# A change to a kernel

A Trainium2 kernel in Tile for eight cores. Each change is traced through the code before it is run; then its result is given, and at the end why.

## The inputs

From the reference program:

~~~python
kernel_name = 'mk_decoder_postln_d1_seqx_r4_3d5645'
~~~

The reference program's inputs, by name, type and shape, before any split over the cores:

~~~text
x: bfloat16 [8, 512, 256]
ctx_768: bfloat16 [8, 512, 192]
L0_attn_Wq: bfloat16 [256, 512]
L0_attn_Wk: bfloat16 [256, 512]
L0_attn_Wv: bfloat16 [256, 512]
L0_attn_Wo: bfloat16 [512, 256]
L0_attn_bo: bfloat16 [256]
L0_xattn_Wq: bfloat16 [256, 256]
L0_xattn_Wk: bfloat16 [192, 256]
L0_xattn_Wv: bfloat16 [192, 256]
L0_xattn_Wo: bfloat16 [256, 256]
L0_xattn_bo: bfloat16 [256]
L0_ffn_U1: bfloat16 [256, 64]
L0_ffn_V1: bfloat16 [64, 1024]
L0_ffn_b1: bfloat16 [1024]
L0_ffn_U2: bfloat16 [1024, 64]
L0_ffn_V2: bfloat16 [64, 256]
L0_ffn_b2: bfloat16 [256]
~~~

## The kernel

This version passes the check below.

~~~python
import concourse.bass as bass
import concourse.tile as tile
from concourse import mybir
from concourse.libnrt import PhysicalAddress, get_dma_mask_from_physical, logical_to_physical_core_id
from concourse.masks import make_identity
BF = mybir.dt.bfloat16
F32 = mybir.dt.float32
ACT = mybir.ActivationFunctionType
ALU = mybir.AluOpType
AX = mybir.AxisListType
ENG = mybir.EngineType
BODY = (ENG.PE, ENG.Activation, ENG.DVE, ENG.Pool, ENG.SP)
def input_shard_spec():
    b = ("core_a", "core_b", "hbm")
    return {"x": (b, None, None), "ctx_768": (b, None, None)}
def kernel(tc, ins, outs):
    nc = tc.nc
    out = outs[0]
    mm = nc.tensor.matmul
    with (
        tc.tile_pool(name="w", bufs=1) as wp,
        tc.tile_pool(name="s", bufs=2) as sp,
        tc.tile_pool(name="ps", bufs=1, space=bass.MemoryType.PSUM) as ps,
    ):
        def W(shape, name, dt=BF):
            return wp.tile(shape, dt, name=name)
        def S(shape, name, dt=BF, bufs=2):
            return sp.tile(shape, dt, name=name, bufs=bufs)
        five = ps.tile([128, 5, 512], F32, name="five")
        turn = [0]
        def big():
            turn[0] ^= 2
            return five[:, turn[0]:turn[0] + 2, :]
        def mid(shape, name, dt=F32):
            return ps.tile(shape, dt, name=name, tag="mid", bufs=3)
        ones = W([128, 128], "ones")
        nc.vector.memset(ones[:], 1.0)
        wide = ones[:].unsqueeze(1).to_broadcast([128, 4, 128])
        sel = W([128, 2], "sel")
        nc.vector.memset(sel[:], 0.0)
        nc.vector.memset(sel[0:64, 0:1], 1.0)
        nc.vector.memset(sel[64:128, 1:2], 1.0)
        zrow = W([1, 128], "zrow")
        nc.vector.memset(zrow[:], 0.0)
        ct = W([128, 4, 128], "ct")
        nc.vector.memset(ct[:], 0.0)
        pTs = [W([65, 128], f"pT{i}") for i in range(2)]
        qss = [W([65, 128], f"qs{i}") for i in range(4)]
        for b in pTs + qss:
            nc.vector.memset(b[64:65, :], 1.0)
        every = [W([128, 8, 256], f"every{t}") for t in range(4)]
        y3 = [W([128, 256], f"y3_{t}") for t in range(4)]
        xn = W([128, 4, 256], "xn")
        nc.sync.dma_start(out=xn[:], in_=ins["x"][0].rearrange("(t p) d -> p t d", p=128))
        def load(name, shape, rearr, eng, **kw):
            t = W(shape, name)
            eng.dma_start(out=t[:], in_=ins[name].rearrange(rearr, **kw))
            return t
        wk = load("L0_attn_Wk", [128, 2, 512], "(c p) h -> p c h", nc.sync, p=128)
        wv = load("L0_attn_Wv", [128, 2, 512], "(c p) h -> p c h", nc.sync, p=128)
        wq = load("L0_attn_Wq", [128, 2, 512], "(c p) h -> p c h", nc.sync, p=128)
        cn = W([128, 4, 192], "cn")
        nc.sync.dma_start(out=cn[:], in_=ins["ctx_768"][0].rearrange("(p t) d -> p t d", p=128))
        xwk = load("L0_xattn_Wk", [96, 2, 256], "(c p) h -> p c h", nc.sync, p=96)
        wo = load("L0_attn_Wo", [128, 4, 256], "(c p) h -> p c h", nc.sync, p=128)
        xwv = load("L0_xattn_Wv", [96, 2, 256], "(c p) h -> p c h", nc.sync, p=96)
        xwq = load("L0_xattn_Wq", [128, 2, 256], "(c p) h -> p c h", nc.sync, p=128)
        bo = W([128, 2, 256], "bo")
        nc.sync.dma_start(out=bo[:, 0, :], in_=ins["L0_attn_bo"][None, :].to_broadcast([128, 256]))
        nc.sync.dma_start(out=bo[:, 1, :], in_=ins["L0_xattn_bo"][None, :].to_broadcast([128, 256]))
        ident = W([128, 128], "ident")
        make_identity(nc, ident[:])
        ident = ident[:]
        mhalf = W([128, 1], "mhalf", F32)
        scr = W([128, 1], "scr", F32)
        nc.gpsimd.memset(mhalf[:], -0.5)
        nc.gpsimd.memset(scr[:], 1.0)
        nc.gpsimd.tensor_tensor(scr[:], scr[:], mhalf[:], ALU.pow)
        va = W([128, 4, 16, 17], "va")
        nc.gpsimd.memset(va[:], 1.0)
        u1 = W([128, 2, 128], "u1")
        nc.gpsimd.memset(u1[:], 0.0)
        u2 = W([128, 8, 128], "u2")
        nc.gpsimd.memset(u2[:], 0.0)
        xb = W([128, 4, 256], "xb", F32)
        nc.gpsimd.tensor_tensor(xb[:], xn[:], bo[:, 0:1, :].to_broadcast([128, 4, 256]), ALU.add)
        xwo = load("L0_xattn_Wo", [128, 2, 256], "(c p) h -> p c h", nc.gpsimd, p=128)
        nc.gpsimd.dma_start(out=u1[:, :, 0:64], in_=ins["L0_ffn_U1"].rearrange("(c p) h -> p c h", p=128))
        nc.gpsimd.dma_start(out=u2[:, :, 0:64], in_=ins["L0_ffn_U2"].rearrange("(c p) h -> p c h", p=128))
        v1 = W([65, 1024], "v1")
        nc.gpsimd.dma_start(out=v1[0:64, :], in_=ins["L0_ffn_V1"][:, :])
        nc.gpsimd.dma_start(out=v1[64:65, :], in_=ins["L0_ffn_b1"][None, :])
        v2 = W([65, 256], "v2")
        nc.gpsimd.dma_start(out=v2[0:64, :], in_=ins["L0_ffn_V2"][:, :])
        nc.gpsimd.dma_start(out=v2[64:65, :], in_=ins["L0_ffn_b2"][None, :])
        with tc.collective(replica_groups=[list(range(8))], shared_outs=[e[:] for e in every], sems=4) as cc:
            def send(t):
                for arm in tc.SwitchCoreId([ENG.Pool, ENG.SP], n=128):
                    rank = arm.logical % 8
                    root = logical_to_physical_core_id(arm.logical - rank)
                    pa = PhysicalAddress.from_phys(root)
                    mask = get_dma_mask_from_physical(arm.pa.phys, root)
                    cc.remote_dma(
                        every[t][:, rank, :], y3[t][:], remote_sem=cc.sems[t],
                        pid=pa.pnc, routing_id=pa.rid, dma_engine_mask=mask,
                    )
                    if rank == 0:
                        senders = [logical_to_physical_core_id(arm.logical + r) for r in range(8)]
                        total = sum(get_dma_mask_from_physical(p, root).bit_count() for p in senders)
                        cc.wait_inc(cc.sems[t], total, acquire=[every[t][:]])
                        nc.sync.dma_start(
                            out=out[:, t * 128:(t + 1) * 128, :].rearrange("r p d -> p r d"), in_=every[t][:]
                        )
            with tc.manual_schedule(engines={ENG.PE, ENG.Activation, ENG.DVE, ENG.Pool}):
                def idle(n):
                    for _ in range(n):
                        p = mid([128, 4, 128], "warm")
                        mm(p[:], ones[:], wide, start=True, stop=True)
                idle(6)
                masks = W([128, 8], "masks", F32)
                nc.vector.tensor_reduce(masks[:], ident.rearrange("p (h d) -> p h d", h=8), AX.X, ALU.add)
                maskb = W([128, 8], "maskb")
                nc.vector.tensor_copy(maskb[:], masks[:])
                xT = W([128, 2, 512], "xT")
                expk = W([128, 4, 512], "expk")
                eq = W([128, 4, 512], "eq")
                v = W([128, 4, 512], "v")
                for t in range(4):
                    p = mid([128, 2, 128], "xTp", BF)
                    for c in range(2):
                        nc.tensor.transpose(p[:, c, :], xn[:, t, c * 128:(c + 1) * 128], ident)
                    dst = xT[:, :, t * 128:(t + 1) * 128]
                    if t % 2:
                        nc.scalar.copy(dst, p[:])
                    else:
                        nc.vector.tensor_copy(dst, p[:])
                for t in range(4):
                    p = mid([128, 512], "kp")
                    for c in range(2):
                        mm(p[:], xT[:, c, t * 128:(t + 1) * 128], wk[:, c, :], start=c == 0, stop=c == 1)
                    nc.scalar.activation(expk[:, t, :], p[:], ACT.Exp)
                for tt in range(2):
                    p = big()
                    for i in range(2):
                        t = 2 * tt + i
                        for c in range(2):
                            mm(p[:, i, :], xT[:, c, t * 128:(t + 1) * 128], wv[:, c, :], start=c == 0, stop=c == 1)
                    if tt:
                        nc.vector.tensor_copy(v[:, 2:4, :], p)
                    else:
                        nc.scalar.copy(v[:, 0:2, :], p)
                rk = W([128, 4], "rk", F32)
                def key_sums():
                    ksp = mid([128, 4], "ksp")
                    for j in range(4):
                        for t in range(4):
                            mm(ksp[:, j:j + 1], expk[:, t, j * 128:(j + 1) * 128], ones[:, 0:1], start=t == 0, stop=t == 3)
                    nc.vector.tensor_scalar(rk[:], ksp[:], 8.0, None, ALU.mult)
                    nc.vector.reciprocal(rk[:], rk[:])
                for j in range(4):
                    p = five[:, 4, :] if j == 3 else mid([128, 512], "qp")[:]
                    for c in range(2):
                        mm(p, wq[:, c, j * 128:(j + 1) * 128], xT[:, c, :], start=c == 0, stop=c == 1)
                    nc.scalar.activation(eq[:, j, :], p, ACT.Exp)
                key_sums()
                zr = W([128, 4, 8, 1], "zr")
                def contexts():
                    ctp = mid([128, 4, 128], "ctp")
                    for j in range(4):
                        for t in range(4):
                            sl = expk[:, t, j * 128:(j + 1) * 128]
                            mm(ctp[:, j, :], v[:, t, j * 128:(j + 1) * 128], sl, start=t == 0, stop=t == 3)
                    nc.vector.tensor_copy(ct[0:64, :, 0:64], ctp[0:64, :, 0:64])
                    nc.vector.tensor_copy(ct[64:128, :, 64:128], ctp[64:128, :, 64:128])
                def query_sums():
                    zp = mid([128, 4, 8], "zp")
                    for t in range(4):
                        for j in range(4):
                            mm(zp[:, t, 2 * j:2 * j + 2], eq[:, j, t * 128:(t + 1) * 128], sel[:], start=True, stop=True)
                    with nc.allow_low_precision("bf16 normaliser"):
                        nc.vector.reciprocal(zr[:, 0:2].rearrange("p t h o -> p t (h o)"), zp[:, 0:2])
                        nc.vector.reciprocal(zr[:, 2:4].rearrange("p t h o -> p t (h o)"), zp[:, 2:4])
                contexts()
                query_sums()
                qn = W([128, 4, 4, 128], "qn")
                def queries_mm(t):
                    p = mid([128, 4, 128], "rp")
                    for h in range(8):
                        half = slice(64 * (h % 2), 64 * (h % 2) + 64)
                        mm(p[half, h // 2, :], zr[:, t, h, :].to_broadcast([128, 64]), ident, start=True, stop=True)
                    return p
                def queries(t, p):
                    nc.vector.tensor_tensor(qn[:, t], eq[:, :, t * 128:(t + 1) * 128], p[:], ALU.mult)
                cT = W([96, 2, 512], "cT")
                kT = [W([128, 512], f"kT{c}") for c in range(2)]
                kz = [[W([128, 512], f"kz{g}_{c}") for c in range(2)] for g in range(8)]
                def keys():
                    p = big()
                    for c in range(2):
                        for d in range(2):
                            mm(p[:, c, :], xwk[:, d, c * 128:(c + 1) * 128], cT[:, d, :], start=d == 0, stop=d == 1)
                    for c in range(2):
                        nc.scalar.copy(kT[c][:], p[:, c, :])
                def spread(pair, c):
                    for g in (2 * pair, 2 * pair + 1):
                        nc.vector.tensor_scalar(kz[g][c][:], kT[c][:], masks[:, g:g + 1], None, ALU.mult)
                def values_mm(t):
                    p = mid([128, 16, 16], "vxp")
                    for d in range(2):
                        mm(p[:].rearrange("p h d -> p (h d)"), cT[:, d, t * 128:(t + 1) * 128], xwv[:, d, :], start=d == 0, stop=d == 1)
                    nc.scalar.copy(va[:, t, :, 0:16], p[:])
                def stats(yp):
                    st = S([128, 6], "st", F32, 3)
                    nc.vector.bn_stats(st[:], yp)
                    mv = S([128, 2], "mv", F32, 3)
                    nc.vector.bn_aggr(mv[:], st[:])
                    rs = S([128, 1], "rs", F32, 3)
                    ve = S([128, 1], "ve", F32, 3)
                    nc.vector.tensor_scalar(ve[:], mv[:, 1:2], 1e-5, None, ALU.add)
                    nc.gpsimd.tensor_tensor(rs[:], ve[:], mhalf[:], ALU.pow)
                    return mv, rs
                def norm(dst, yp, mv, rs):
                    nc.vector.tensor_scalar(dst, yp, mv[:, 0:1], rs[:], ALU.subtract, ALU.mult)
                def transpose256(dst, src):
                    p = mid([128, 2, 128], "tp", BF)
                    for c in range(2):
                        nc.tensor.transpose(p[:, c, :], src[:, c * 128:(c + 1) * 128], ident)
                    nc.vector.tensor_copy(dst, p[:])
                x1T = W([128, 4, 2, 128], "x1T")
                qT = W([128, 2, 512], "qT")
                cws = [W([128, 256], f"cw{j}") for j in range(4)]
                y1s, mvs, x1s, x1b = {}, {}, {}, {}
                def residual1():
                    yp = five[:, 4, 0:256]
                    mm(yp, ones[0:1, :], bo[0:1, 0, :], start=True, stop=False)
                    for c in range(2):
                        mm(yp[:, c * 128:(c + 1) * 128], xT[:, c, 0:128], ident, start=False, stop=False)
                    y1s[0] = yp
                def attend_mm(t):
                    if t:
                        y1s[t] = mid([128, 256], "yp")[:]
                    for j in range(4):
                        mm(y1s[t], qn[:, t, j, :], cws[j][:], start=t > 0 and j == 0, stop=j == 3)
                def attend_sum(t):
                    if t:
                        yp = y1s[t]
                        y1s[t] = S([128, 256], "y1", F32, 4)[:]
                        nc.vector.tensor_tensor(y1s[t], yp, xb[:, t, :], ALU.add)
                    mvs[t] = stats(y1s[t])
                def attend(t):
                    attend_mm(t)
                    attend_sum(t)
                def attend_norm(t):
                    x1s[t] = S([128, 256], "x1", BF, 4)
                    norm(x1s[t][:], y1s[t], *mvs[t])
                    x1b[t] = S([128, 256], "x1b", F32, 4)
                    nc.gpsimd.tensor_tensor(x1b[t][:], x1s[t][:], bo[:, 1, :], ALU.add)
                def prefix(t):
                    transpose256(x1T[:, t], x1s[t][:])
                    yield 2
                    p = mid([128, 2, 128], "qTp")
                    for c in range(2):
                        for d in range(2):
                            mm(p[:, c, :], xwq[:, d, c * 128:(c + 1) * 128], x1T[:, t, d, :], start=d == 0, stop=d == 1)
                    nc.vector.tensor_copy(qT[:, :, t * 128:(t + 1) * 128], p[:])
                    yield 1
                ops = {}
                def score(i, b, shift=None):
                    t, s = divmod(i, 8)
                    c, pair = divmod(s, 4)
                    p = five[:, (2 * i + b) % 5, :]
                    if shift is not None:
                        rows = shift[:].unsqueeze(1).to_broadcast([16, 4, 128])
                        mm(p.rearrange("p (m n) -> p m n", m=4), pick[:, 2 * s + b, :], rows, start=True, stop=False)
                    for mc in range(4):
                        ms = slice(mc * 128, (mc + 1) * 128)
                        mm(p[:, ms], kz[2 * pair + b][c][:, ms], qT[:, c, t * 128:(t + 1) * 128], start=shift is None, stop=shift is None or mc == 3)
                def expo(i):
                    P = S([128, 2, 512], "P", BF, 4)
                    lo = min(2 * i % 5, (2 * i + 1) % 5)
                    src = five[:, 0:5:4, :] if 2 * i % 5 == 4 else five[:, lo:lo + 2, :]
                    nc.scalar.activation(P[:], src, ACT.Exp, scale=0.25)
                    return P
                def weigh(i, P):
                    t, s = divmod(i, 8)
                    if s == 0:
                        ops[t] = mid([128, 16, 17], "op")
                    for b in range(2):
                        h = 2 * s + b
                        k = 1 - b if 2 * i % 5 == 4 else b
                        for mc in range(4):
                            mm(ops[t][:, h, :], P[:, k, mc * 128:(mc + 1) * 128], va[:, mc, h, :], start=mc == 0, stop=mc == 3)
                hs = [W([128, 1024], f"h{t}", F32) for t in range(3)]
                gs = [W([128, 1024], f"g{t}") for t in range(4)]
                x2s = [W([128, 256], f"x2_{t}") for t in range(4)]
                x2Ts = [W([128, 2, 128], f"x2T{t}") for t in range(4)]
                q2s, y3s = {}, {}
                def weighted(t):
                    rec = S([128, 16, 1], "rec", F32)
                    nc.vector.reciprocal(rec[:], ops[t][:, :, 16:17])
                    on = S([128, 256], "on")
                    nc.vector.tensor_tensor(on[:].rearrange("p (h d) -> p h d", h=16), ops[t][:, :, 0:16], rec[:].to_broadcast([128, 16, 16]), ALU.mult)
                    return on
                def suffix(t):
                    on = weighted(t)
                    yield 2
                    oT = S([128, 2, 128], "oT")
                    transpose256(oT[:], on[:])
                    yield 1
                    yp = mid([128, 256], "y2p")
                    for c in range(2):
                        mm(yp[:], oT[:, c, :], xwo[:, c, :], start=c == 0, stop=c == 1)
                    y2 = S([128, 256], "y2", F32)
                    nc.vector.tensor_tensor(y2[:], yp[:], x1b[t][:], ALU.add)
                    st = stats(y2[:])
                    yield 4
                    norm(x2s[t][:], y2[:], *st)
                    yield 2
                    transpose256(x2Ts[t][:], x2s[t][:])
                    yield 2
                    pp = mid([128, 128], "pp")
                    for c in range(2):
                        mm(pp[:], u1[:, c, :], x2Ts[t][:, c, :], start=c == 0, stop=c == 1)
                    pT = pTs[t % 2]
                    nc.vector.tensor_copy(pT[0:64, :], pp[0:64, :])
                    yield 2
                    for half in range(2):
                        hp = mid([128, 512], "hp")
                        for f in range(4):
                            mm(hp[:, f * 128:(f + 1) * 128], v1[:, (4 * half + f) * 128:(4 * half + f + 1) * 128], pT[:], start=True, stop=True)
                        nc.vector.tensor_copy(hs[t][:, half * 512:(half + 1) * 512], hp[:])
                        yield 1
                def gate(t):
                    nc.scalar.activation(gs[t][:], hs[t][:], ACT.Gelu_apprx_tanh)
                def narrow_mm(t, fs):
                    for f in fs:
                        mm(q2s[t][:], u2[:, f, :], gs[t][:, f * 128:(f + 1) * 128], start=f == 0, stop=f == 7)
                def narrow(t):
                    q2s[t] = mid([128, 128], "fq")
                    narrow_mm(t, range(8))
                def residual3(t, yp):
                    mm(yp, zrow[:], bo[0:1, 1, :], start=True, stop=False)
                    for c in range(2):
                        mm(yp[:, c * 128:(c + 1) * 128], x2Ts[t][:, c, :], ident, start=False, stop=False)
                    y3s[t] = yp
                def widen(t):
                    mm(y3s[t], qss[t][:], v2[:], start=False, stop=True)
                def finish(t):
                    norm(y3[t][:], y3s[t], *mvs[t])
                chk = W([128, 128], "chk", F32)
                ok = W([128, 164], "ok")
                bad = W([1, 1], "bad", mybir.dt.int32)
                top = W([128, 36], "top")
                ksq = [W([128, 512], f"ksq{c}") for c in range(2)]
                def check_keys():
                    p = mid([128, 8, 8], "kk")
                    for c in range(2):
                        for m in range(4):
                            mm(p[:, 4 * c + m, :], ksq[c][:, m * 128:(m + 1) * 128], maskb[:], start=True, stop=True)
                    nc.vector.tensor_copy(chk[:, 0:64], p[:].rearrange("p a b -> p (a b)"))
                qsqs = [W([128, 2, 128], f"qsq{t}") for t in range(4)]
                def squares(src, dst):
                    for a, b in zip(src, dst):
                        nc.gpsimd.tensor_tensor(b[:], a[:], a[:], ALU.mult)
                def square_queries(t):
                    sl = qT[:, :, t * 128:(t + 1) * 128]
                    nc.gpsimd.tensor_tensor(qsqs[t][:], sl, sl, ALU.mult)
                def check_queries(ts):
                    p = mid([128, 3, 2, 8], "qq")
                    for k, t in enumerate(ts):
                        for c in range(2):
                            mm(p[:, k, c, :], qsqs[t][:, c, :], maskb[:], start=True, stop=True)
                    n = len(ts)
                    dst = chk[:, 64 + 16 * ts[0]:64 + 16 * (ts[0] + n)]
                    nc.vector.tensor_copy(dst, p[:, 0:n].rearrange("p k a b -> p (k a b)"))
                def check_sums():
                    for val, a, n in ((rk[:], 0, 4), (zr[:].rearrange("p t h o -> p (t h o)"), 4, 32)):
                        nc.gpsimd.tensor_scalar(top[:, a:a + n], val, 1e25, None, ALU.is_le)
                        nc.gpsimd.tensor_scalar(ok[:, a:a + n], val, 1e-30, None, ALU.is_ge)
                    nc.gpsimd.tensor_tensor(ok[:, 0:36], ok[:, 0:36], top[:], ALU.mult)
                def check_all():
                    nc.gpsimd.tensor_scalar(ok[:, 36:164], chk[:], 289.0, None, ALU.is_le)
                def verdict():
                    p = mid([1, 164], "cnt")
                    mm(p[:], ones[:, 0:1], ok[:], start=True, stop=True)
                    cnt = W([1, 1], "cnt", F32)
                    nc.vector.tensor_reduce(cnt[:], p[:], AX.X, ALU.add)
                    nc.vector.tensor_scalar(bad[:], cnt[:], 128 * 164 - 0.5, None, ALU.is_lt)
                pick = W([16, 16, 128], "pick")
                pick2 = W([8, 8, 64], "pick2")
                nkT = W([4, 128], "nkT")
                nkB = W([4, 4, 128], "nkB")
                nqT = W([8, 512], "nqT")
                def negT(dst, mx, n):
                    neg = S([128, 16], "neg")
                    nc.vector.tensor_scalar(neg[:, 0:n], mx, -1.0, None, ALU.mult)
                    p = mid([16, 128], "negp", BF)
                    nc.tensor.transpose(p[0:n, :], neg[:, 0:n], ident)
                    nc.vector.tensor_copy(dst, p[0:n, :])
                def shifted():
                    nc.vector.tensor_copy(pick[:], ident[0:16, 0:16].unsqueeze(2).to_broadcast([16, 16, 128]))
                    nc.vector.tensor_copy(pick2[:], ident[0:8, 0:8].unsqueeze(2).to_broadcast([8, 8, 64]))
                    kmx = S([128, 4], "kmx", F32)
                    for j in range(4):
                        p = mid([128, 512], "kp")
                        for c in range(2):
                            mm(p[:], wk[:, c, j * 128:(j + 1) * 128], xT[:, c, :], start=c == 0, stop=c == 1)
                        nc.vector.tensor_reduce(kmx[:, j:j + 1], p[:], AX.X, ALU.max)
                    negT(nkT[:], kmx[:], 4)
                    diag = ident[0:4, 0:4].unsqueeze(2).to_broadcast([4, 4, 128])
                    nc.vector.tensor_tensor(nkB[:], nkT[:].unsqueeze(1).to_broadcast([4, 4, 128]), diag, ALU.mult)
                    for t in range(4):
                        ts = slice(t * 128, (t + 1) * 128)
                        p = mid([128, 512], "kp")
                        mm(p[:], ones[0:4, :], nkB[:].rearrange("k j p -> k (j p)"), start=True, stop=False)
                        for c in range(2):
                            mm(p[:], xT[:, c, ts], wk[:, c, :], start=False, stop=c == 1)
                        nc.scalar.activation(expk[:, t, :], p[:], ACT.Exp)
                        p = mid([128, 512], "qp")
                        for c in range(2):
                            mm(p[:], xT[:, c, ts], wq[:, c, :], start=c == 0, stop=c == 1)
                        qmx = S([128, 8], "qmx", F32)
                        nc.vector.tensor_reduce(qmx[:], p[:].rearrange("p (h d) -> p h d", h=8), AX.X, ALU.max)
                        negT(nqT[:, ts], qmx[:], 8)
                    for j in range(4):
                        p = mid([128, 512], "qp")
                        mm(p[:], pick2[:, 2 * j:2 * j + 2, :].rearrange("p h d -> p (h d)"), nqT[:], start=True, stop=False)
                        for c in range(2):
                            mm(p[:], wq[:, c, j * 128:(j + 1) * 128], xT[:, c, :], start=False, stop=c == 1)
                        nc.scalar.activation(eq[:, j, :], p[:], ACT.Exp)
                    key_sums()
                    contexts()
                    query_sums()
                    for j in range(4):
                        p = mid([128, 256], "cwp")
                        mm(p[:], ct[:, j, :], wo[:, j, :], start=True, stop=True)
                        nc.vector.tensor_scalar(cws[j][:], p[:], rk[:, j:j + 1], None, ALU.mult)
                    residual1()
                    for t in range(4):
                        queries(t, queries_mm(t))
                        attend(t)
                        attend_norm(t)
                        for _ in prefix(t):
                            pass
                        smx = S([128, 16], "smx", F32)
                        for s in range(8):
                            c, pair = divmod(s, 4)
                            p = big()
                            for b in range(2):
                                mm(p[:, b, :], qT[:, c, t * 128:(t + 1) * 128], kz[2 * pair + b][c][:], start=True, stop=True)
                            nc.vector.tensor_reduce(smx[:, 2 * s:2 * s + 2], p, AX.X, ALU.max)
                        shift = S([16, 128], "shift")
                        negT(shift[:], smx[:], 16)
                        for i in range(8 * t, 8 * t + 8):
                            for b in range(2):
                                score(i, b, shift)
                            weigh(i, expo(i))
                        if t < 3:
                            for _ in suffix(t):
                                pass
                work = []
                clock = [0]
                def advance():
                    for item in reversed(list(work)):
                        if item[1] <= clock[0]:
                            n = next(item[0], None)
                            if n is None:
                                work.remove(item)
                            else:
                                item[1] = clock[0] + n
                    clock[0] += 1
                pt = mid([96, 2, 512], "cTp", BF)
                for c in range(2):
                    for t in range(4):
                        nc.tensor.transpose(pt[:, c, t * 128:(t + 1) * 128], cn[:, t, c * 96:(c + 1) * 96], ident)
                p = big()
                p3 = mid([128, 256], "cwp3")
                for j in range(4):
                    dst = p3[:] if j == 3 else p[:, j // 2, (j % 2) * 256:(j % 2 + 1) * 256]
                    mm(dst, ct[:, j, :], wo[:, j, :], start=True, stop=True)
                r0 = queries_mm(0)
                for j in range(3):
                    nc.scalar.mul(cws[j][:], p[:, j // 2, (j % 2) * 256:(j % 2 + 1) * 256], rk[:, j:j + 1])
                nc.vector.tensor_scalar(cws[3][:], p3[:], rk[:, 3:4], None, ALU.mult)
                queries(0, r0)
                residual1()
                attend_mm(0)
                nc.vector.tensor_copy(cT[:], pt[:])
                keys()
                attend_sum(0)
                r1 = queries_mm(1)
                queries(1, r1)
                for t in range(2):
                    values_mm(t)
                attend_norm(0)
                squares(kT, ksq)
                spread(0, 0)
                attend_mm(1)
                pre = prefix(0)
                next(pre)
                values_mm(2)
                spread(1, 0)
                next(pre)
                values_mm(3)
                spread(2, 0)
                spread(3, 0)
                for i in range(2):
                    for b in range(2):
                        score(i, b)
                score(2, 0)
                flag = []
                steps = {
                    0: lambda: (spread(0, 1), attend_sum(1)),
                    1: lambda: spread(1, 1),
                    2: lambda: (spread(2, 1), attend_norm(1)),
                    3: lambda: (spread(3, 1), work.append([prefix(1), clock[0]])),
                    4: lambda: queries(2, queries_mm(2)),
                    5: lambda: attend(2),
                    6: lambda: check_keys(),
                    7: lambda: attend_norm(2),
                    8: lambda: work.append([prefix(2), clock[0]]),
                    10: lambda: (queries(3, queries_mm(3)), square_queries(0)),
                    11: lambda: square_queries(1),
                    12: lambda: attend(3),
                    13: lambda: square_queries(2),
                    14: lambda: check_sums(),
                    15: lambda: attend_norm(3),
                    17: lambda: check_queries([0, 1, 2]),
                    18: lambda: work.append([prefix(3), clock[0]]),
                    20: lambda: square_queries(3),
                    22: lambda: check_queries([3]),
                    23: lambda: check_all(),
                    25: lambda: verdict(),
                    27: lambda: flag.append(nc.values_load(bad[0:1, 0:1], engines=BODY, min_val=0, max_val=1)),
                }
                for i in range(32):
                    t, s = divmod(i, 8)
                    P = expo(i)
                    if i + 2 < 32:
                        score(i + 2, 1)
                    if i + 3 < 32:
                        score(i + 3, 0)
                    if i in steps:
                        steps[i]()
                    advance()
                    weigh(i, P)
                    if s == 7 and t < 3:
                        g = suffix(t)
                        work.append([g, clock[0] + next(g)])
                    advance()
                def tail(on):
                    for t in range(3):
                        gate(t)
                    y2p = mid([128, 256], "y2p")
                    mm(y2p[:], ones[0:1, :], bo[0:1, 1, :], start=True, stop=False)
                    for c in range(2):
                        mm(y2p[:, c * 128:(c + 1) * 128], x1T[:, 3, c, :], ident, start=False, stop=False)
                    idle(2)
                    oT = S([128, 2, 128], "oT")
                    transpose256(oT[:], on[:])
                    residual3(0, five[:, 0, 0:256])
                    for c in range(2):
                        mm(y2p[:], oT[:, c, :], xwo[:, c, :], start=False, stop=c == 1)
                    residual3(1, five[:, 1, 0:256])
                    st = stats(y2p[:])
                    narrow(0)
                    nc.vector.tensor_copy(qss[0][0:64, :], q2s[0][0:64, :])
                    norm(x2s[3][:], y2p[:], *st)
                    narrow(1)
                    widen(0)
                    nc.scalar.copy(qss[1][0:64, :], q2s[1][0:64, :])
                    idle(1)
                    narrow(2)
                    transpose256(x2Ts[3][:], x2s[3][:])
                    widen(1)
                    nc.scalar.copy(qss[2][0:64, :], q2s[2][0:64, :])
                    pp = mid([128, 128], "pp")
                    for c in range(2):
                        mm(pp[:], u1[:, c, :], x2Ts[3][:, c, :], start=c == 0, stop=c == 1)
                    nc.vector.tensor_copy(pTs[1][0:64, :], pp[0:64, :])
                    mvs[0] = stats(y3s[0])
                    residual3(2, five[:, 2, 0:256])
                    for half in range(2):
                        hp = five[:, 3 + half, :]
                        for f in range(4):
                            mm(hp[:, f * 128:(f + 1) * 128], v1[:, (4 * half + f) * 128:(4 * half + f + 1) * 128], pTs[1][:], start=True, stop=True)
                        nc.scalar.activation(gs[3][:, half * 512:(half + 1) * 512], hp, ACT.Gelu_apprx_tanh)
                    mvs[1] = stats(y3s[1])
                    finish(0)
                    send(0)
                    widen(2)
                    y3p = mid([128, 256], "y3p")
                    residual3(3, y3p[:])
                    q2s[3] = mid([128, 128], "fq")
                    narrow_mm(3, range(4))
                    idle(1)
                    mvs[2] = stats(y3s[2])
                    finish(1)
                    send(1)
                    narrow_mm(3, range(4, 8))
                    nc.vector.tensor_copy(qss[3][0:64, :], q2s[3][0:64, :])
                    widen(3)
                    finish(2)
                    mvs[3] = stats(y3s[3])
                    send(2)
                    finish(3)
                    send(3)
                assert not work
                on = weighted(3)
                with tc.If(flag[0] == 1, preferred_fallthrough_block=False) as safe:
                    shifted()
                    tail(weighted(3))
                with safe.Else():
                    tail(on)
~~~

## The check

Each version is built for the chip and then run in the instruction-level simulator with its race detector on. The run must end, and the outputs must be finite and agree with the reference within bounds. A version can fail by a data race, a semaphore race, a deadlock, NaN or inf, wrong values, a read of memory that it has not written, or a refusal by the build. The simulator fills memory that was never written with NaN and refuses most reads of bytes that still belong to an earlier tile. Tile gives a tile its slot at its first write; tiles of one tag take their slots in the order in which the code first writes them, while other ready work may be reordered; a deadlock over slots is found when the kernel is built. The race detector takes semaphore waits and drains, with what follows from them, as order. Queue order serves between TensorE's matmuls and transposes, except in the row-tile case below; on another engine it does not order a compute instruction's write after an earlier compute instruction's read, whatever the distance. It also counts as data races, when nothing orders them, two engines on one PSUM bank and 32-partition quadrant, reads included; two matmuls from different row tiles of one tiling mode into one bank and quadrant; and two Pool instructions in which different Q7 cores both read or both write the same 16 partitions, the cores being counted from each operand's start partition. A wait on an engine's compute instruction covers its earlier compute instructions. Most reads of SBUF or PSUM bytes last written under another tensor's name are refused, padding included.

## Change 1, to the kernel above

~~~diff
--- before.py
+++ after.py
@@ -9,6 +9,7 @@
 ALU = mybir.AluOpType
 AX = mybir.AxisListType
 ENG = mybir.EngineType
+SYNC = mybir.DependencyInfo(mybir.DependencyClass.Sync, mybir.DependencyReason.DATA)
 BODY = (ENG.PE, ENG.Activation, ENG.DVE, ENG.Pool, ENG.SP)
 def input_shard_spec():
     b = ("core_a", "core_b", "hbm")
@@ -28,6 +29,30 @@
             return sp.tile(shape, dt, name=name, bufs=bufs)
         five = ps.tile([128, 5, 512], F32, name="five")
         turn = [0]
+        past, writer, reader = [], {}, {}
+        tracked = [True]
+        def touch(op, banks, write):
+            if not tracked[0]:
+                return
+            ins = op.ins
+            keep = [o for o, bs, w in past if (w or write) and not bs.isdisjoint(banks)]
+            for e in (ENG.PE, ENG.Activation, ENG.DVE):
+                if e != ins.engine:
+                    tc.declare_no_dep(ins, group=f"five {e}", keep=[o for o in keep if o.engine == e], reason="other bank")
+            need = {}
+            for b in banks:
+                for o in (reader.get(b), None if write else writer.get(b)):
+                    if o is not None:
+                        need[o.name] = o
+                if write:
+                    writer[b] = ins
+                    reader.pop(b, None)
+                else:
+                    reader[b] = ins
+            for name in (n for n, o in need.items() if o.engine != ins.engine):
+                tc.add_manual_dep(ins, name, SYNC, reason="same bank")
+            tc.add_to_no_dep_group(f"five {ins.engine}", ins)
+            past.append((ins, frozenset(banks), write))
         def big():
             turn[0] ^= 2
             return five[:, turn[0]:turn[0] + 2, :]
@@ -141,14 +166,15 @@
                     nc.scalar.activation(expk[:, t, :], p[:], ACT.Exp)
                 for tt in range(2):
                     p = big()
+                    b0 = turn[0]
                     for i in range(2):
                         t = 2 * tt + i
                         for c in range(2):
-                            mm(p[:, i, :], xT[:, c, t * 128:(t + 1) * 128], wv[:, c, :], start=c == 0, stop=c == 1)
+                            touch(mm(p[:, i, :], xT[:, c, t * 128:(t + 1) * 128], wv[:, c, :], start=c == 0, stop=c == 1), {b0 + i}, True)
                     if tt:
-                        nc.vector.tensor_copy(v[:, 2:4, :], p)
+                        touch(nc.vector.tensor_copy(v[:, 2:4, :], p), {b0, b0 + 1}, False)
                     else:
-                        nc.scalar.copy(v[:, 0:2, :], p)
+                        touch(nc.scalar.copy(v[:, 0:2, :], p), {b0, b0 + 1}, False)
                 rk = W([128, 4], "rk", F32)
                 def key_sums():
                     ksp = mid([128, 4], "ksp")
@@ -160,8 +186,12 @@
                 for j in range(4):
                     p = five[:, 4, :] if j == 3 else mid([128, 512], "qp")[:]
                     for c in range(2):
-                        mm(p, wq[:, c, j * 128:(j + 1) * 128], xT[:, c, :], start=c == 0, stop=c == 1)
-                    nc.scalar.activation(eq[:, j, :], p, ACT.Exp)
+                        o = mm(p, wq[:, c, j * 128:(j + 1) * 128], xT[:, c, :], start=c == 0, stop=c == 1)
+                        if j == 3:
+                            touch(o, {4}, True)
+                    o = nc.scalar.activation(eq[:, j, :], p, ACT.Exp)
+                    if j == 3:
+                        touch(o, {4}, False)
                 key_sums()
                 zr = W([128, 4, 8, 1], "zr")
                 def contexts():
@@ -198,9 +228,9 @@
                     p = big()
                     for c in range(2):
                         for d in range(2):
-                            mm(p[:, c, :], xwk[:, d, c * 128:(c + 1) * 128], cT[:, d, :], start=d == 0, stop=d == 1)
-                    for c in range(2):
-                        nc.scalar.copy(kT[c][:], p[:, c, :])
+                            touch(mm(p[:, c, :], xwk[:, d, c * 128:(c + 1) * 128], cT[:, d, :], start=d == 0, stop=d == 1), {turn[0] + c}, True)
+                    for c in range(2):
+                        touch(nc.scalar.copy(kT[c][:], p[:, c, :]), {turn[0] + c}, False)
                 def spread(pair, c):
                     for g in (2 * pair, 2 * pair + 1):
                         nc.vector.tensor_scalar(kz[g][c][:], kT[c][:], masks[:, g:g + 1], None, ALU.mult)
@@ -209,9 +239,11 @@
                     for d in range(2):
                         mm(p[:].rearrange("p h d -> p (h d)"), cT[:, d, t * 128:(t + 1) * 128], xwv[:, d, :], start=d == 0, stop=d == 1)
                     nc.scalar.copy(va[:, t, :, 0:16], p[:])
-                def stats(yp):
+                def stats(yp, banks=None):
                     st = S([128, 6], "st", F32, 3)
-                    nc.vector.bn_stats(st[:], yp)
+                    o = nc.vector.bn_stats(st[:], yp)
+                    if banks:
+                        touch(o, banks, False)
                     mv = S([128, 2], "mv", F32, 3)
                     nc.vector.bn_aggr(mv[:], st[:])
                     rs = S([128, 1], "rs", F32, 3)
@@ -219,8 +251,10 @@
                     nc.vector.tensor_scalar(ve[:], mv[:, 1:2], 1e-5, None, ALU.add)
                     nc.gpsimd.tensor_tensor(rs[:], ve[:], mhalf[:], ALU.pow)
                     return mv, rs
-                def norm(dst, yp, mv, rs):
-                    nc.vector.tensor_scalar(dst, yp, mv[:, 0:1], rs[:], ALU.subtract, ALU.mult)
+                def norm(dst, yp, mv, rs, banks=None):
+                    o = nc.vector.tensor_scalar(dst, yp, mv[:, 0:1], rs[:], ALU.subtract, ALU.mult)
+                    if banks:
+                        touch(o, banks, False)
                 def transpose256(dst, src):
                     p = mid([128, 2, 128], "tp", BF)
                     for c in range(2):
@@ -232,27 +266,29 @@
                 y1s, mvs, x1s, x1b = {}, {}, {}, {}
                 def residual1():
                     yp = five[:, 4, 0:256]
-                    mm(yp, ones[0:1, :], bo[0:1, 0, :], start=True, stop=False)
-                    for c in range(2):
-                        mm(yp[:, c * 128:(c + 1) * 128], xT[:, c, 0:128], ident, start=False, stop=False)
+                    touch(mm(yp, ones[0:1, :], bo[0:1, 0, :], start=True, stop=False), {4}, True)
+                    for c in range(2):
+                        touch(mm(yp[:, c * 128:(c + 1) * 128], xT[:, c, 0:128], ident, start=False, stop=False), {4}, True)
                     y1s[0] = yp
                 def attend_mm(t):
                     if t:
                         y1s[t] = mid([128, 256], "yp")[:]
                     for j in range(4):
-                        mm(y1s[t], qn[:, t, j, :], cws[j][:], start=t > 0 and j == 0, stop=j == 3)
+                        o = mm(y1s[t], qn[:, t, j, :], cws[j][:], start=t > 0 and j == 0, stop=j == 3)
+                        if not t:
+                            touch(o, {4}, True)
                 def attend_sum(t):
                     if t:
                         yp = y1s[t]
                         y1s[t] = S([128, 256], "y1", F32, 4)[:]
                         nc.vector.tensor_tensor(y1s[t], yp, xb[:, t, :], ALU.add)
-                    mvs[t] = stats(y1s[t])
+                    mvs[t] = stats(y1s[t], None if t else {4})
                 def attend(t):
                     attend_mm(t)
                     attend_sum(t)
                 def attend_norm(t):
                     x1s[t] = S([128, 256], "x1", BF, 4)
-                    norm(x1s[t][:], y1s[t], *mvs[t])
+                    norm(x1s[t][:], y1s[t], *mvs[t], None if t else {4})
                     x1b[t] = S([128, 256], "x1b", F32, 4)
                     nc.gpsimd.tensor_tensor(x1b[t][:], x1s[t][:], bo[:, 1, :], ALU.add)
                 def prefix(t):
@@ -274,12 +310,13 @@
                         mm(p.rearrange("p (m n) -> p m n", m=4), pick[:, 2 * s + b, :], rows, start=True, stop=False)
                     for mc in range(4):
                         ms = slice(mc * 128, (mc + 1) * 128)
-                        mm(p[:, ms], kz[2 * pair + b][c][:, ms], qT[:, c, t * 128:(t + 1) * 128], start=shift is None, stop=shift is None or mc == 3)
+                        o = mm(p[:, ms], kz[2 * pair + b][c][:, ms], qT[:, c, t * 128:(t + 1) * 128], start=shift is None, stop=shift is None or mc == 3)
+                        touch(o, {(2 * i + b) % 5}, True)
                 def expo(i):
                     P = S([128, 2, 512], "P", BF, 4)
                     lo = min(2 * i % 5, (2 * i + 1) % 5)
                     src = five[:, 0:5:4, :] if 2 * i % 5 == 4 else five[:, lo:lo + 2, :]
-                    nc.scalar.activation(P[:], src, ACT.Exp, scale=0.25)
+                    touch(nc.scalar.activation(P[:], src, ACT.Exp, scale=0.25), {2 * i % 5, (2 * i + 1) % 5}, False)
                     return P
                 def weigh(i, P):
                     t, s = divmod(i, 8)
@@ -339,14 +376,19 @@
                     q2s[t] = mid([128, 128], "fq")
                     narrow_mm(t, range(8))
                 def residual3(t, yp):
-                    mm(yp, zrow[:], bo[0:1, 1, :], start=True, stop=False)
-                    for c in range(2):
-                        mm(yp[:, c * 128:(c + 1) * 128], x2Ts[t][:, c, :], ident, start=False, stop=False)
+                    o = [mm(yp, zrow[:], bo[0:1, 1, :], start=True, stop=False)]
+                    for c in range(2):
+                        o.append(mm(yp[:, c * 128:(c + 1) * 128], x2Ts[t][:, c, :], ident, start=False, stop=False))
+                    if t < 3:
+                        for k in o:
+                            touch(k, {t}, True)
                     y3s[t] = yp
                 def widen(t):
-                    mm(y3s[t], qss[t][:], v2[:], start=False, stop=True)
+                    o = mm(y3s[t], qss[t][:], v2[:], start=False, stop=True)
+                    if t < 3:
+                        touch(o, {t}, True)
                 def finish(t):
-                    norm(y3[t][:], y3s[t], *mvs[t])
+                    norm(y3[t][:], y3s[t], *mvs[t], {t} if t < 3 else None)
                 chk = W([128, 128], "chk", F32)
                 ok = W([128, 164], "ok")
                 bad = W([1, 1], "bad", mybir.dt.int32)
@@ -477,10 +519,12 @@
                 p3 = mid([128, 256], "cwp3")
                 for j in range(4):
                     dst = p3[:] if j == 3 else p[:, j // 2, (j % 2) * 256:(j % 2 + 1) * 256]
-                    mm(dst, ct[:, j, :], wo[:, j, :], start=True, stop=True)
+                    o = mm(dst, ct[:, j, :], wo[:, j, :], start=True, stop=True)
+                    if j < 3:
+                        touch(o, {turn[0] + j // 2}, True)
                 r0 = queries_mm(0)
                 for j in range(3):
-                    nc.scalar.mul(cws[j][:], p[:, j // 2, (j % 2) * 256:(j % 2 + 1) * 256], rk[:, j:j + 1])
+                    touch(nc.scalar.mul(cws[j][:], p[:, j // 2, (j % 2) * 256:(j % 2 + 1) * 256], rk[:, j:j + 1]), {turn[0] + j // 2}, False)
                 nc.vector.tensor_scalar(cws[3][:], p3[:], rk[:, 3:4], None, ALU.mult)
                 queries(0, r0)
                 residual1()
@@ -578,14 +622,14 @@
                     for c in range(2):
                         mm(pp[:], u1[:, c, :], x2Ts[3][:, c, :], start=c == 0, stop=c == 1)
                     nc.vector.tensor_copy(pTs[1][0:64, :], pp[0:64, :])
-                    mvs[0] = stats(y3s[0])
+                    mvs[0] = stats(y3s[0], {0})
                     residual3(2, five[:, 2, 0:256])
                     for half in range(2):
                         hp = five[:, 3 + half, :]
                         for f in range(4):
-                            mm(hp[:, f * 128:(f + 1) * 128], v1[:, (4 * half + f) * 128:(4 * half + f + 1) * 128], pTs[1][:], start=True, stop=True)
-                        nc.scalar.activation(gs[3][:, half * 512:(half + 1) * 512], hp, ACT.Gelu_apprx_tanh)
-                    mvs[1] = stats(y3s[1])
+                            touch(mm(hp[:, f * 128:(f + 1) * 128], v1[:, (4 * half + f) * 128:(4 * half + f + 1) * 128], pTs[1][:], start=True, stop=True), {3 + half}, True)
+                        touch(nc.scalar.activation(gs[3][:, half * 512:(half + 1) * 512], hp, ACT.Gelu_apprx_tanh), {3 + half}, False)
+                    mvs[1] = stats(y3s[1], {1})
                     finish(0)
                     send(0)
                     widen(2)
@@ -594,7 +638,7 @@
                     q2s[3] = mid([128, 128], "fq")
                     narrow_mm(3, range(4))
                     idle(1)
-                    mvs[2] = stats(y3s[2])
+                    mvs[2] = stats(y3s[2], {2})
                     finish(1)
                     send(1)
                     narrow_mm(3, range(4, 8))
@@ -608,7 +652,9 @@
                 assert not work
                 on = weighted(3)
                 with tc.If(flag[0] == 1, preferred_fallthrough_block=False) as safe:
+                    tracked[0] = False
                     shifted()
                     tail(weighted(3))
+                    tracked[0] = True
                 with safe.Else():
                     tail(on)
~~~

### Trace

1. Hunks in order.
 - Header: adds `SYNC`, a synchronising data dependency.
 - `touch(op, banks, write)`: calls `declare_no_dep` against groups `five PE`, `five Activation`, `five DVE`. It keeps only past operations on a shared bank, adds edges from `reader` and `writer`, and puts the instruction in its engine's group.
 - Values: matmuls and the two copies, banks 2,3 then 0,1.
 - Query j == 3: matmuls and Exp, bank 4.
 - `keys`: matmuls and ACT copies, banks 0,1.
 - `stats`, `norm`: optional `banks`.
 - `residual1`, `attend_mm(0)`, `attend_sum(0)`, `attend_norm(0)`: bank 4.
 - `score`, `expo`: rotating banks.
 - `residual3`, `widen`, `finish`: banks 0 to 2.
 - cwp matmuls and `nc.scalar.mul(cws[j]...)`: banks 2,3.
 - `tail`: gelu halves on banks 3,4, plus `stats` on 0 to 2.
 - `tracked` is False in the safe branch.
 No shape, slot or pool size changes.

2. Bank numbers. `turn` starts at 0, so `big()` yields 2, 0, 2, 0 for values tt=0, values tt=1, cwp and keys. `b0 + i`, `turn[0] + j // 2` and `turn[0] + c` are evaluated before the next `big()`. cwp j=0,1 lie in bank 2 and j=2 in bank 3; `p3` holds j=3 in a `mid` slot. The labels match the addresses.

3. Does the ring keep its order? At i=0, `expo(0)` reads banks 0,1; then `score(2, 1)` writes (4+1)%5 = 0 and `score(3, 0)` writes 6%5 = 1. Each first matmul finds `reader[b]` = expo(0) and gets a SYNC edge. At i=2, `expo` reads banks 4 and 0 through `five[:, 0:5:4, :]`, labelled {4, 0}. At i=31 it reads 62%5 = 2 and 3. A read takes the edge from `writer[b]`, the bank's last matmul, and a wait on it covers earlier TensorE instructions. The remaining three matmuls of a score have no reader edge; they stand behind the first in the TensorE queue, and the Trainium skill's tensor engine page says matmuls start and complete in program order. The ring closes.

4. Can several readers of one bank be lost, as `reader` holds one? Bank 4 is read by `bn_stats` and then by `norm`, both on DVE. `score(2, 0)` waits on the later one, which covers the earlier. Two engines reading one bank always have TensorE writes between: eq's Exp, then `residual1`, then DVE. For bank 0: DVE copies v, `keys` writes, ACT copies kT. A read also takes an edge on an earlier reader of another engine. Closed.

5. Branches. The safe branch traces with `tracked[0] = False`, so its instructions get no exemption, join no group and leave the dictionaries alone. The Else branch's `residual3(0)` finds reader[0] = expo(30), `residual3(1)` the same, and `residual3(2)` and gelu half 0 find expo(31). Bank 4's reader is expo(29). These match the loop's last reads. `shifted` calls `big()` 4 × 8 = 32 times, so `turn` comes back unchanged.

6. What does an exemption remove? `tc.declare_no_dep(ins, group=..., keep=...)` names an instruction and a group of instructions; it names no tensor. An edge to a group member outside `keep` is dropped even if another buffer needs it. The printed lines do not show a per-tensor limit. So for each pair of touched instructions on different engines, is there a shared buffer other than `five`?

7. Pairs tested.
 - `v` is written by touched copies, but its reader in `contexts` is an untouched matmul.
 - `eq[:, 3]` is read by untouched `query_sums` and `queries`.
 - `kT` is read by untouched `spread` and `squares`.
 - `P` is read by untouched `weigh`.
 - `gs[3]` is read by untouched `narrow_mm`.
 - `x1s[0]` and `y3` go to untouched transposes and sends.
 - `kz`, `qT`, `qss`, `x2Ts`, `pTs` have untouched writers.
 - `cws[0..2]` is written by `touch(nc.scalar.mul(cws[j][:], ...), {turn[0] + j // 2}, False)` on ACT, banks 2,2,3. It is read by `attend_mm(0)`: `o = mm(y1s[t], qn[:, t, j, :], cws[j][:], ...)` followed by `touch(o, {4}, True)`. Both ends are touched.

8. Trace of `attend_mm(0)`, j=0. `banks` = {4}, write True. `past` holds the three muls as ({2}), ({2}), ({3}), each disjoint from {4}. For `five Activation`, `keep` holds only the eq j=3 Exp. The muls were added to that group by `add_to_no_dep_group`. Thus the edge for `cws[0]` is among those declared away. The `need` loop looks only at `reader[4]`, which `residual1`'s first matmul has popped; it adds nothing. The same holds for j=1 and j=2. `cws[3]` is written by an untouched DVE `tensor_scalar`, so its edge stays.

9. Does another wait order the ACT muls before those reads? `residual1` waits on the eq j=3 Exp, which precedes the muls on ACT. `queries(0, r0)` supplies `qn`; it runs on DVE behind `cws[3]`'s scaling and reads `eq` and the `rp` tile, not the muls' output. The `mid` tiles taken here, `cTp`, `cwp3`, `rp`, replace tiles whose last readers are earlier work, not the muls. `nc.vector.tensor_copy(cT[:], pt[:])` comes later in order and does not wait on ACT's muls. `keys()`, whose banks 0,1 were last read by DVE, adds no ACT wait either and stands after `attend_mm(0)`. No printed line supplies the order.

10. What would the reads meet? DVE's `cws[3]` scaling and the 512-column `queries(0)` probably take longer than three 256-column ACT muls, so the data is likely there in time. A lucky schedule gives correct values, but the race detector asks for a wait. `attend_mm(1)` is untouched at t=1 and keeps its `cws` edges, too late to protect t=0.

11. Remaining places. `norm(..., *mvs[t], banks)` passes mv and rs first, then banks, in the right order. `residual3(3)` and `widen(3)` use `y3p` and skip `touch`. No new operand or memory is used.

12. Weighing. The bank bookkeeping holds. The fault is the unordered ACT write and TensorE read of `cws[0..2]` in `attend_mm(0)`, present whatever the timing, if the exemption covers whole instruction pairs as its arguments say. A pass would need it limited to `five`. The forecast is a data race in SBUF.

Verdict before the run: it fails with a data race (chance of passing: 27 in 100).

### Result

The version failed with a data race.

~~~text
concourse.bass_interp.WorkerRaceCondition: Worker process crashed during simulation: 1 (exit code 1), 2 (exit code 1), 3 (exit code 1), 4 (exit code 1), 5 (exit code 1), 6 (exit code 1), 7 (exit code 1), 8 (exit code 1)
Worker 1 raised bass_rust.RaceCondition: Single-core race (core 0)
READ(cw0_346) without proper synchronization with prior op WRITE(cw0_346) which is Activation instruction #12, but this READ is only synchronized with Activation instructions through #11.
Prior Instruction I-403 : ACT Activation wait:S[PE_88]>=96 out=[dt.bfloat16@cw0_346_set:[[256, 128], [1, 256]]] in=[dt.float32@five_103_set+1024:[[2560, 128], [1, 256]], 0, dt.float32@rk_250_set:[[4, 128], [1, 1]], 0] func=ActivationFunctionType.Identity  layer=timed_kernel
Current Instruction I-411 :  PE Matmult out=[dt.float32@five_103_set+2048:[[2560, 128], [1, 256]]] in=[dt.bfloat16@cw0_346_set:[[256, 128], [1, 256]], dt.bfloat16@qn_324_set:[[2048, 128], [1, 128]]] start_tensor_calc=False stop_tensor_calc=False tile_size=(128, 128) tile_position=(0, 0) ldweights=False  layer=timed_kernel
Prior Instruction Traceback:
File "kernel.py", line 527, in kernel
touch(nc.scalar.mul(cws[j][:], p[:, j // 2, (j % 2) * 256:(j % 2 + 1) * 256], rk[:, j:j + 1]), {turn[0] + j // 2}, False)
Current Instruction Traceback:
File "kernel.py", line 531, in kernel
attend_mm(0)
File "kernel.py", line 277, in attend_mm
o = mm(y1s[t], qn[:, t, j, :], cws[j][:], start=t > 0 and j == 0, stop=j == 3)
~~~

## Trying a fix

Step 8 found it: I-403, the ACT mul and Activation instruction #12, writes cw0; I-411, the PE matmul in `attend_mm(0)`, is synchronized only through #11. The repair must retain that edge for `cws[0..2]`; step 7 lists no other pair touched at both ends.

~~~diff
--- before.py
+++ after.py
@@ -32,13 +32,13 @@
         past, writer, reader = [], {}, {}
         tracked = [True]
-        def touch(op, banks, write):
+        def touch(op, banks, write, also=()):
             if not tracked[0]:
                 return
             ins = op.ins
-            keep = [o for o, bs, w in past if (w or write) and not bs.isdisjoint(banks)]
+            keep = [o for o, bs, w in past if (w or write) and not bs.isdisjoint(banks)] + list(also)
             for e in (ENG.PE, ENG.Activation, ENG.DVE):
                 if e != ins.engine:
                     tc.declare_no_dep(ins, group=f"five {e}", keep=[o for o in keep if o.engine == e], reason="other bank")
-            need = {}
+            need = {o.name: o for o in also}
             for b in banks:
                 for o in (reader.get(b), None if write else writer.get(b)):
@@ -265,4 +265,5 @@
                 cws = [W([128, 256], f"cw{j}") for j in range(4)]
                 y1s, mvs, x1s, x1b = {}, {}, {}, {}
+                scales = []
                 def residual1():
                     yp = five[:, 4, 0:256]
@@ -277,5 +278,5 @@
                         o = mm(y1s[t], qn[:, t, j, :], cws[j][:], start=t > 0 and j == 0, stop=j == 3)
                         if not t:
-                            touch(o, {4}, True)
+                            touch(o, {4}, True, scales[j:j + 1])
                 def attend_sum(t):
                     if t:
@@ -525,5 +526,7 @@
                 r0 = queries_mm(0)
                 for j in range(3):
-                    touch(nc.scalar.mul(cws[j][:], p[:, j // 2, (j % 2) * 256:(j % 2 + 1) * 256], rk[:, j:j + 1]), {turn[0] + j // 2}, False)
+                    o = nc.scalar.mul(cws[j][:], p[:, j // 2, (j % 2) * 256:(j % 2 + 1) * 256], rk[:, j:j + 1])
+                    touch(o, {turn[0] + j // 2}, False)
+                    scales.append(o.ins)
                 nc.vector.tensor_scalar(cws[3][:], p3[:], rk[:, 3:4], None, ALU.mult)
                 queries(0, r0)
~~~

Each of the first three matmuls of `attend_mm(0)` now keeps its own ACT mul out of the exemption and takes a SYNC edge on it; j=3 gets an empty slice and keeps its untouched DVE edge. The edges point backwards in program order, so they add no cycle, and no memory is added. The remaining risk is another dropped edge, or a fault at the Else branch, that the early stop hid. Chance of passing: 83 in 100.

The patched version passed the check.

The run confirms that the three kept edges suffice in the simulator; the patched version was not run on a chip. The patch cures the fault. It keeps each mul out of the exemption and also adds a SYNC edge to it. It restores only order that the first kernel had and leaves the other exemptions between different banks of `five` in place. The printed code shows no other place to mend.

## Why change 1 failed

The message shows the rule that step 6 left open: the exemption covers the instruction pair and not one tensor. In the first kernel Tile's own tracking of `cws` drew that edge.

A chip could be harmed: the Trainium skill's architecture page says engines run in parallel and synchronise only through semaphores, so PE could read `cws` before ACT has written it. Such an early read was not run on a chip.

The trace in hindsight. The forecast before the first run was right. Steps 7 to 9 decided it.

Step 6 rested on unseen builder behaviour; the message settles that the exemption takes the `cws` edge too. The patched version's pass agrees with step 7, which found no other pair touched at both ends.

Step 10, "probably take longer", is a guess that no printed run times. The finding does not need it.

The bank counts in steps 2, 3 and 5 recount correctly.

To carry over. When a change exempts instruction pairs from dependency tracking because their regions of one buffer are disjoint, list every other buffer that both instructions touch and at least one writes (in PSUM, reads by two engines count too), and check that its edge is kept or that another wait gives the same order.
